# A change to a kernel

A Trainium2 kernel in Tile. Each change is traced through the code before it is run; then its result is given, and at the end why.

## The inputs

From the reference program:

~~~python
kernel_name = 'mk_gnn_preln_d1_gnn_r8_1a2732'
def setup_inputs(seed: int=0):
    np.random.seed(seed)
    _w = jnp.asarray
    def _rec_inputs():
        import jax
        import jax.numpy as jnp
        _gk = jax.random.key(seed)
        x = -0.0001394 + 0.9999 * jax.random.normal(jax.random.fold_in(_gk, 1), (6250, 768), jnp.float32)
        src = jax.random.randint(jax.random.fold_in(_gk, 2), (100000,), 0, 6250, jnp.int32)
        dst = jax.random.randint(jax.random.fold_in(_gk, 3), (100000,), 0, 6250, jnp.int32)
        _o = jnp.argsort(dst, stable=True)
        src = src[_o]
        dst = dst[_o]
        return (x, src, dst)
    x, src, dst = _rec_inputs()
    def _L0_gnn_setup():
        import jax, jax.numpy as jnp
        import numpy as np
        N = 6250
        E = 200000
        IN_DIM = 768
        HID = 256
        OUT_DIM = 768
        HEADS = 4
        NEG_SLOPE = 0.2
        def gat_conv(x, src, dst, W, a_src, a_dst, bias, heads):
            n = x.shape[0]
            h = (x @ W).reshape(n, heads, -1)
            alpha_s = (h * a_src[None]).sum(-1)
            alpha_d = (h * a_dst[None]).sum(-1)
            e = jax.nn.leaky_relu(alpha_s[src] + alpha_d[dst], NEG_SLOPE)
            m = jax.ops.segment_max(e, dst, num_segments=n)
            e = jnp.exp(e - m[dst])
            denom = jax.ops.segment_sum(e, dst, num_segments=n)
            alpha = e / (denom[dst] + 1e-16)
            out = jax.ops.segment_sum(h[src] * alpha[:, :, None], dst, num_segments=n)
            return out.reshape(n, -1) + bias
        key = jax.random.key(seed)
        ks = jax.random.split(key, 12)
        C1 = HID // HEADS
        x = jax.random.normal(ks[0], (N, IN_DIM), dtype=jnp.float32)
        edge_index = jax.random.randint(ks[1], (2, E), 0, N, dtype=jnp.int64)
        sc = lambda f: 1.0 / np.sqrt(f)
        W1 = jax.random.normal(ks[2], (IN_DIM, HEADS * C1), jnp.float32) * sc(IN_DIM)
        a_src1 = jax.random.normal(ks[3], (HEADS, C1), jnp.float32) * sc(C1)
        a_dst1 = jax.random.normal(ks[4], (HEADS, C1), jnp.float32) * sc(C1)
        b1 = jnp.zeros((HEADS * C1,), jnp.float32)
        W2 = jax.random.normal(ks[5], (HID, HID), jnp.float32) * sc(HID)
        a_src2 = jax.random.normal(ks[6], (1, HID), jnp.float32) * sc(HID)
        a_dst2 = jax.random.normal(ks[7], (1, HID), jnp.float32) * sc(HID)
        b2 = jnp.zeros((HID,), jnp.float32)
        Wm1 = jax.random.normal(ks[8], (HID, HID), jnp.float32) * sc(HID)
        bm1 = jnp.zeros((HID,), jnp.float32)
        Wm2 = jax.random.normal(ks[9], (HID, OUT_DIM), jnp.float32) * sc(HID)
        bm2 = jnp.zeros((OUT_DIM,), jnp.float32)
        return {'x': x, 'edge_index': edge_index, 'W1': W1, 'a_src1': a_src1, 'a_dst1': a_dst1, 'b1': b1, 'W2': W2, 'a_src2': a_src2, 'a_dst2': a_dst2, 'b2': b2, 'Wm1': Wm1, 'bm1': bm1, 'Wm2': Wm2, 'bm2': bm2}
    _L0_gnn_all = _L0_gnn_setup()
    _L0_gnn_in = {k: v for k, v in _L0_gnn_all.items() if k in ('W1', 'a_src1', 'a_dst1', 'b1', 'W2', 'a_src2', 'a_dst2', 'b2', 'Wm1', 'bm1', 'Wm2', 'bm2')}
    del _L0_gnn_all
    return {'x': x, 'src': src, 'dst': dst, 'L0_gnn_W1': _L0_gnn_in['W1'], 'L0_gnn_a_src1': _L0_gnn_in['a_src1'], 'L0_gnn_a_dst1': _L0_gnn_in['a_dst1'], 'L0_gnn_b1': _L0_gnn_in['b1'], 'L0_gnn_W2': _L0_gnn_in['W2'], 'L0_gnn_a_src2': _L0_gnn_in['a_src2'], 'L0_gnn_a_dst2': _L0_gnn_in['a_dst2'], 'L0_gnn_b2': _L0_gnn_in['b2'], 'L0_gnn_Wm1': _L0_gnn_in['Wm1'], 'L0_gnn_bm1': _L0_gnn_in['bm1'], 'L0_gnn_Wm2': _L0_gnn_in['Wm2'], 'L0_gnn_bm2': _L0_gnn_in['bm2']}
~~~

## The kernel

This version passes the check below. Parts that the changes do not touch are left out, as marked.

~~~python
from contextlib import ExitStack
from types import SimpleNamespace
import concourse.bass as bass
import concourse.tile as tile
from concourse import mybir
from concourse.bass import ds
from concourse.masks import make_identity
from concourse._compat import with_exitstack
F32 = mybir.dt.float32
BF16 = mybir.dt.bfloat16
I32 = mybir.dt.int32
AF = mybir.ActivationFunctionType
ALU = mybir.AluOpType
AX = mybir.AxisListType
P = 128
N = 6250
E = 100000
IN_DIM = 768
HID = 256
OUT_DIM = 768
# ... lines 21 to 23 left out
NT = -(-N // P)
NQ = 4 * NT
TPG = 4
NG = NQ
# ... lines 28 to 41 left out
SOON_AT = {2 * g + 1: i for i, g in enumerate(SOON_GROUP)}
SOON_FROM, SOON_HELD = min(SOON), 16
TURNED = [0, 1, *range(29, NT - 1, 3)]
BARE = 8
SHORT = NG - 28
NEXT = [NT - m for m in (8, 7, 7, 6, 6, 5, 5, 4, 4, 3)]
NEXT_GROUP = [16 * i + 11 for i in range(len(NEXT))]
NEXT_AT = {2 * g + 1: i for i, g in enumerate(NEXT_GROUP)}
# ... lines 50 to 61 stand in the diff
                 NT - 4: [374, 375, 376, 378, 379, 381], NT - 3: [381, 381, 382, 384, 385, 387]}.items()})
@with_exitstack
def kernel_body(
    ctx: ExitStack,
# ... lines 66 to 71 stand in the diff
    dst_rows: bass.AP,
    src_rows: bass.AP,
    W1: bass.AP,
    a1: bass.AP,
    b12: bass.AP,
    W2: bass.AP,
    W2T: bass.AP,
    A2: bass.AP,
    Wm1: bass.AP,
    bm1: bass.AP,
    Wm2: bass.AP,
    bm2: bass.AP,
    out: bass.AP,
):
    nc = tc.nc
    KI = IN_DIM // P
    KH = HID // P
    def pool(name, bufs, **kw):
        return ctx.enter_context(tc.tile_pool(name=name, bufs=bufs, **kw))
    const = pool("const", 1)
    dram = pool("dram", 1, space=bass.MemoryType.DRAM)
    edges_stack = ExitStack()
    ps = edges_stack.enter_context(tc.tile_pool(name="ps", bufs=2, space=bass.MemoryType.PSUM))
    def bcast(src, n, off=0):
        return bass.AP(tensor=src.tensor, offset=src.offset + off, ap=[[0, P], [1, n]])
    nc.scalar.preload_act_table_set("natural_log_exp_and_others")
    ident = const.tile([P, P], F32, name="ident")
    make_identity(nc, ident)
# ... lines 100 to 114 left out
    both_ps = ps.tile([P, 4 * P], F32, name="iota_ps", bufs=1)
# ... lines 116 to 140 left out
    RW = {1: 4 * (HID // 4 + 1), 2: HID + 2}
# ... lines 142 to 147 left out
    def with_scores(ps, wp, W, WT, A, K, H, name):
        loaded = weights_in(wp, WT, A, K, H, name)
        w = wp.tile([P, K, HID + 2 * H], F32, name=name)
        nc.sync.dma_start(w[:, :, :HID], W.rearrange("(k p) f -> p k f", p=P))
        scores_in(ps, w, *loaded, K, H)
        return w
    def weights_in(wp, WT, A, K, H, name):
        a = wp.tile([P, KH, 2 * H], F32, name=f"{name}a")
        nc.scalar.dma_start(a, A.rearrange("(j p) h -> p j h", p=P))
        wt = wp.tile([P, KH, K * P], F32, name=f"{name}T")
        nc.sync.dma_start(wt, WT.rearrange("(j p) f -> p j f", p=P))
        return wt, a
    def scores_in(ps, w, wt, a, K, H, tag="e", bufs=None):
        nc.vector.tensor_copy(w[:, :, HID:], scores(ps, wt, a, K, H, tag, bufs))
    def scores(ps, wt, a, K, H, tag, bufs):
        p = ps.tile([P, K, 2 * H], F32, name="aps", tag=tag, **({"bufs": bufs} if bufs else {}))
# ... lines 164 to 176 left out
    def load_x(xp, i):
        n = min(P, N - i * P)
        t = xp.tile([P, IN_DIM], F32, name="xt", tag="xt")
# ... lines 180 to 189 left out
    def edge_places(ones):
        dst_i = ones.tile([P, NET], I32, name="dst_i")
        dri = ones.tile([NCH, CH], I32, name="dri")
        for to, of in ((src_i, src_cols), (dst_i, dst_cols), (dri, dst_rows)):
            nc.sync.dma_start(to, of)
            for _ in range(4):
                yield
        for k in range(2):
            soon_places(k)
            yield
        nc.sync.dma_start(bT12.rearrange("p l k -> p (l k)"), b12)
        yield
        b = ones.tile([P, OUT_DIM // P], F32, name="b")
        with nc.allow_non_contiguous_dma(reason="768 numbers"):
            nc.sync.dma_start(b, bm2.rearrange("(p k) -> p k", p=P))
        yield
        for _ in range(13):
            yield
        drm = ones.tile([NCH, CH], BF16, name="drm")
        nc.scalar.activation(dst_f, dst_i, AF.Copy)
        yield
        for d, to in ((dst_i, dcol), (dri, drm)):
            nc.vector.tensor_scalar(d, d, PAD_DST | P - 1, None, ALU.bitwise_and)
            yield
            nc.scalar.activation(to, d, AF.Copy)
            yield
        nc.sync.dma_start(dmod_d, drm)
        bp = ones.tile([P, 3, OUT_DIM // P], BF16, name="bp")
        rest = ones.tile([P, 2, OUT_DIM // P], F32, name="brest")
        in_parts(nc.vector, [bp[:, k] for k in range(3)], b, rest[:, 0], rest[:, 1])
        yield
# ... lines 221 to 223 left out
    bT = {layer: bT12[:, layer - 1] for layer in (1, 2)}
    gp = edges_stack.enter_context(tc.tile_pool(name="gathered", bufs=AHEAD + 2))
# ... lines 226 to 228 left out
    bm2_d = dram.tile([3, OUT_DIM], BF16, name="bm2_d")
    half_free = {1: [], 2: []}
    def rows_in(layer):
        return gp.tile([P, TPG, max(TW.values())], F32, name="G")[:, :, :TW[layer]]
    def pair_in(layer):
        if half_free[layer]:
            return half_free[layer].pop()
        G = rows_in(layer)
        half_free[layer].append(G[:, 2:])
# ... lines 238 to 248 left out
    def soon_places(k):
        step, n = TPG * (SOON_GROUP[2] - SOON_GROUP[0]), len(SOON[k::2])
        assert all(b - a == step // TPG for a, b in zip(SOON_GROUP, SOON_GROUP[2:]))
        first = 2 * soon_pair[k]
        of = src_i[:, first:first + step * n].rearrange("p (n s) -> p n s", s=step)[:, :, :2]
        ok = soon_ok[:, k, :n]
        nc.vector.tensor_tensor(ok, of, soon_end[:, k, :n].unsqueeze(2).to_broadcast([P, n, 2]), ALU.is_lt)
        nc.vector.tensor_tensor(soon_i[:, k, :n], of, ok, ALU.mult)
    def soon_rows(there):
        for i in range(len(SOON)):
            if SOON[i] == there:
                soon_G[i] = pair_in(1)
                for t in range(2):
                    nc.gpsimd.indirect_dma_start(
                        out=soon_G[i][:, t], out_offset=None, in_=table[1][:there * P],
                        in_offset=bass.IndirectOffsetOnAxis(ap=soon_i[:, i % 2, i // 2, t:t + 1], axis=0))
    def soon_away(held):
        for i in list(soon_G)[:max(len(soon_G) - held, 0)]:
            nc.sync.dma_start(soon_d[i], soon_G.pop(i).rearrange("p t c -> p (t c)"))
# ... lines 268 to 273 left out
    def soon_hits(pool, k):
        i, t = divmod(k, 2)
# ... lines 276 to 282 left out
    def present(pool, ok):
        d = pool.tile([P, P], F32, name="present", bufs=2)
        nc.scalar.activation(d, ident, AF.Copy, scale=ok)
        return d
    def soon_missing(pool, G, k):
        if 0 <= k < 2 * len(SOON):
            i, t = divmod(k, 2)
            there, hit = SOON[i], soon_hit.pop(k)
            assert not any(T in renewed for T in range(there, NT))
            d = present(pool, soon_ok[:, i % 2, i // 2, t:t + 1])
            soon_p[k] = ps.tile([P, NW[1]], F32, name="missing1", tag="n")
# ... lines 294 to 297 left out
    def soon_whole(G, k):
        if 0 <= k < 2 * len(SOON):
            i, t = divmod(k, 2)
            nc.scalar.activation(G[soon_pair[i] // 2][:, 2 + t, :NW[1]], soon_p.pop(k), AF.Copy)
# ... lines 302 to 306 left out
    def next_places(i):
        of = src_i[:, 2 * next_pair[i]:2 * next_pair[i] + 2]
        nc.vector.tensor_scalar(next_ok[:, i], of, float(NEXT[i] * P), None, ALU.is_lt)
        nc.vector.tensor_tensor(next_i[:, i], of, next_ok[:, i], ALU.mult)
    def next_rows():
        for i, there in enumerate(NEXT):
            next_G[i] = pair_in(2)
            for t in range(2):
                nc.gpsimd.indirect_dma_start(
                    out=next_G[i][:, t], out_offset=None, in_=table[2][:there * P],
                    in_offset=bass.IndirectOffsetOnAxis(ap=next_i[:, i, t:t + 1], axis=0))
    def next_away():
        for i in range(len(NEXT)):
            nc.sync.dma_start(next_d[i], next_G.pop(i))
# ... lines 321 to 334 left out
    def next_missing(pool, i, t):
        there, hit = NEXT[i], next_hit.pop((i, t))
        d = present(pool, next_ok[:, i, t:t + 1])
        next_p[i, t] = ps.tile([P, NW[2]], F32, name="missing2", tag="parts", bufs=1)
# ... lines 339 to 342 left out
    def next_whole(G, i, t):
        nc.scalar.activation(G[next_pair[i] // 2][:, 2 + t, :NW[2]], next_p.pop((i, t)), AF.Copy)
    def next_steps(g, pool, G):
        for i, at in enumerate(NEXT_GROUP):
            if g == max(at - 12, 0):
                next_back(pool, i)
                next_sources(pool, i)
            for t in range(2):
                first = at - 7 + 4 * t
                if g == first - 1:
                    next_hits(pool, i, t)
                if g == first:
                    next_missing(pool, i, t)
                if g == first + 2:
                    next_whole(G, i, t)
    edges_stack.enter_context(tc.manual_schedule())
    with tc.tile_pool(name="w1p", bufs=1) as wp, tc.tile_pool(name="x1", bufs=6) as xp, \
            tc.tile_pool(name="wk1", bufs=3) as wk, tc.tile_pool(name="once", bufs=1) as ones:
        xs, xTs, means, cents, rs = {}, {}, {}, {}, {}
        def fetch_x(i):
            xs[i], _ = load_x(xp, i)
        def fetch_xT(i):
            if i in TURNED:
                return
            xTs[i] = xp.tile([P, KI, P], F32, name="xTt")
            nc.sync.dma_start(xTs[i], xT[i].rearrange("p (k n) -> p k n", k=KI))
        def moments(i):
            xt = xs[i] if i in TURNED else xs.pop(i)
            stats = wk.tile([P, 2, nc.vector.BN_STATS_DIM], F32, name="stats")
            for j in range(2):
                nc.vector.bn_stats(stats[:, j], xt[:, j * 384:(j + 1) * 384])
# ... lines 374 to 380 left out
        def spread_means(i):
            mv, rstd = means[i]
            if i in TURNED:
# ... lines 384 to 386 left out
                half = KI // 2
# ... lines 388 to 393 left out
            m_ps = ps.tile([P, P], F32, name="mean_ps", tag="n")
            nc.tensor.transpose(m_ps, mv[:, 0:1].to_broadcast([P, P]), ident)
            means[i] = m_ps, rstd
        def centre(i):
            m_ps, rstd = means.pop(i)
# ... lines 399 to 519 left out
    def prepare(wk, layer, H):
        win = wk.tile([P, NG + 4, 3 * H if layer == 1 else 1], BF16 if layer == 1 else F32, name="win")
        own = wk.tile([P, NT, H], F32, name="own")
        with tc.tile_pool(name=f"prep{layer}", bufs=1) as tmp:
            return prepared(tmp, layer, H, win, own)
    def prepared(wk, layer, H, win, own):
        s, d = sd[layer][:, :, :H], sd[layer][:, :, H:]
        rho = wk.tile([P, NT, H], F32, name="rho")
        nc.scalar.activation(rho, d, AF.Exp, scale=SLOPE - 1.0)
# ... lines 529 to 540 left out
        for q in range(4):
            r = slice(32 * q, 32 * q + 32)
            to = win[r, q:q + NG].rearrange("p (n j) k -> p n j k", j=4)
            of = pv[r].to_broadcast([32, NT, 4, win.shape[2]])
# ... lines 545 to 573 left out
    def layer_edges(layer, H, node, pre, matched, pre_pool):
        C = HID // H
        with tc.tile_pool(name=f"eg{layer}", bufs=6) as eg, \
                tc.tile_pool(name=f"hw{layer}", bufs=4 if layer == 1 else 11) as hwp, \
                tc.tile_pool(name=f"sum{layer}", bufs=4) as sums, \
                tc.tile_pool(name=f"sm{layer}", bufs=4) as sm:
            G, hot, e_ps, o_ps = {}, {}, {}, {}
            parts = {}
            if layer == 1:
                bank = ps.tile([P, 4 * P], F32, name="factors", tag="factors", bufs=1)
                factors, rest_ps = bank[:, :2 * 16 * 3 * H], bank[:, 2 * 16 * 3 * H:]
                factors = factors.rearrange("p (s t k) -> p s t k", s=2, t=16)
# ... lines 586 to 590 left out
            def gather(g):
                if not 0 <= g < NG:
                    return
                at = SOON_AT if layer == 1 else NEXT_AT
# ... lines 595 to 609 left out
            def make_mask(u):
# ... lines 611 to 614 left out
                at = u % 4 * 8 * P
                nc.scalar.activation(mask[u][:, a:b], drow[u // 4][:, at + a:at + b], AF.Abs,
                                     bias=less_p)
# ... lines 618 to 640 left out
            def met(t):
                (_, _, a, _), (_, at, _, b) = ranges(t)
                return slice(a, at + b)
            def parts_out(t):
                if t >= NT:
                    return
                to = sm.tile([P, 16, 3 * H], F32, name="parts_sb", bufs=3)
                nc.scalar.activation(to[:, met(t)], parts[t][:, met(t)], AF.Copy)
                parts[t] = to
            def join(t):
                if t >= NT:
                    return
                e_ps[t] = factors[:, t % 2]
                nc.vector.tensor_reduce(
                    e_ps[t][:, met(t), :H],
                    parts.pop(t)[:, met(t)].rearrange("p t (h k) -> p t h k", k=3), AX.X, ALU.add)
            def group(g, first, n, one_by_one=False):
                of = slice(first, min(first + n, tiles(g)[-1] + 1))
                if of.start >= of.stop:
                    return
                n, u = of.stop - of.start, g // 2
                Gg = G[g][:, of]
                if layer == 1:
                    e1, e2 = Gg[:, :, RW[1]:RW[1] + 4], Gg[:, :, RW[1] + 4:NW[1]]
                    at = TPG * (g % 4) + first
                    rho, v, w = (e_ps[g // 4][:, at:at + n, k * H:(k + 1) * H] for k in range(3))
                    nc.vector.tensor_mul(v, e2, rho)
                    nc.vector.tensor_max(w, v, e1)
                    hw = hwp.tile([P, TPG, H, C + 1], F32, name="hw")
                    nc.vector.tensor_mul(
                        hw[:, of], Gg[:, :, :RW[1]].rearrange("p t (h c) -> p t h c", h=H),
                        w.unsqueeze(3).to_broadcast([P, n, H, C + 1]))
                else:
                    row, e1, e2 = node.rho_row(u), Gg[:, :, HID:HID + 1], Gg[:, :, HID + 2:NW[2]]
                    step = 1 if one_by_one else 2
                    for k in range(of.start, of.stop, step):
                        m = min(step, of.stop - k)
                        for i in range(k, k + m):
                            nc.vector.tensor_scalar(u_ps[:, i % 2], row, e2[:, i - first], e1[:, i - first],
                                                    ALU.mult, ALU.max)
                        at = k % 2
                        nc.vector.tensor_mul(hot[g][:, k:k + m], hot[g][:, k:k + m], u_ps[:, at:at + m])
                begins = u not in o_ps
                if begins:
                    o_ps[u] = ps.tile([P, RW[layer]], F32, name="o_ps", tag="o", bufs=3)
                order = list(range(of.start, of.stop))
                if layer == 2 and n == TPG:
                    order = order[2:] + order[:2]
                for k in order:
                    r = (hw[:, k].rearrange("p h c -> p (h c)") if layer == 1 else
                         Gg[:, k - first, :RW[2]])
                    nc.tensor.matmul(o_ps[u], hot[g][:, k], r, start=(begins and k == order[0]),
                                     stop=(g % 2 == 1 and of.stop == tiles(g)[-1] + 1 and k == order[-1]))
# ... lines 694 to 698 left out
            done, run, late, begun = {}, {}, [], {}
            def take_sum(u):
                acc = sums.tile([P, RW[layer]], F32, name="acc")
                if u == 0:
                    nc.vector.tensor_copy(acc, o_ps.pop(u))
                else:
                    nc.vector.scalar_tensor_tensor(acc, run[0], keep[:, u % 2:u % 2 + 1],
                                                   o_ps.pop(u), ALU.mult, ALU.add)
                for Q in (2 * u - 1, 2 * u):
                    t, q = divmod(Q, 4)
                    if not 0 <= t < NT - 1:
                        continue
                    if q == 0:
                        done[t] = sums.tile([P, RW[layer]], F32, name="sum", bufs=3)
                    r = slice(32 * q, 32 * q + 32)
                    nc.scalar.activation(done[t][r], acc[r], AF.Copy)
                    if q == 3:
                        late.append(node.steps(t, done.pop(t)))
# ... lines 717 to 722 left out
            def gather_up(u):
                if u == NU - 1:
                    late.append(node.steps(NT - 1, None, run[0], o_ps.pop(u)))
# ... lines 726 to 729 left out
            def advance(g, half=0):
                if layer == 2:
                    for step in list(late):
                        at = STEPS_AT[begun[step]]
                        while at and at[0] <= 2 * g + half:
                            at.pop(0)
                            next(step, 0)
                        if not at:
                            late.remove(step)
                    return
                for _ in range(2 if NG - 4 <= g < NG - 2 else 1):
# ... lines 741 to 770 left out
            def last_pairs():
                idle_ps = ps.tile([P, 4 * P], F32, name="idle_ps", tag="o", bufs=3)
                def stay_warm(n):
                    for _ in range(n):
# ... lines 775 to 789 left out
                last = node.steps(NT - 1, None, run[0], o_ps.pop(NU - 1))
                for of in (last, last, before, last, before, before, last):
                    next(of, 0)
# ... lines 793 to 798 left out
            for g in range(NG):
                t, j = divmod(g, 4)
# ... lines 801 to 804 left out
                if g == NG - 2:
                    at_end.append(g)
# ... lines 807 to 815 left out
                if taken_up(2 * g) is not None:
# ... lines 817 to 836 left out
                if layer == 1:
                    for i, at in enumerate(SOON_GROUP):
                        for k, hits_at in ((2 * i, at - (8 if at <= SHORT else 6)), (2 * i + 1, at - (5 if at <= SHORT else 4))):
# ... lines 840 to 845 left out
                        if g == at - 13:
# ... lines 847 to 860 left out
                if taken_up(2 * g + 1) is not None:
                    gather_up(taken_up(2 * g + 1))
                hot.pop(g, None)
# ... lines 864 to 869 left out
    def turn(o, p):
        for j in range(KH):
            nc.tensor.transpose(p[:, j], o[:, j * P:(j + 1) * P], ident)
    def straighten(wk, layer, p):
        rT = wk.tile([P, KH, P], F32, name="rT")
        for j in range(KH):
            nc.scalar.activation(rT[:, j], p[:, j], AF.Relu, bias=bT[layer][:, j:j + 1])
        return rT
    with tc.tile_pool(name="w2p", bufs=1) as wp, tc.tile_pool(name="wk2", bufs=2) as wk:
        soon_away(SOON_HELD // 2)
        w2 = wp.tile([P, KH, HID + 2], F32, name="w2")
        nc.sync.dma_start(w2[:, :, :HID], W2.rearrange("(k p) f -> p k f", p=P))
        w2_in = weights_in(wp, W2T, A2, KH, 1, "w2")
        class Node1:
# ... lines 884 to 888 left out
            def keep_own(self, own, rest_ps):
                n = 0
                for to in (own_ps, rest_ps):
                    m = min(NT - n, to.shape[1] // 4)
                    to = to[:, :4 * m].rearrange("p (n h) -> p n h", h=4)
                    nc.vector.tensor_copy(to, own[:, n:n + m])
                    self.own.extend(to[:, k] for k in range(m))
# ... lines 896 to 905 left out
            def steps(self, t, sum_, most=None, last=None):
                C = HID // 4
                if most is None:
                    if not at_end:
                        yield from rest(10 if t < NT - 5 else 2)
# ... lines 911 to 919 left out
                p = ps.tile([P, KH, P], F32, name="tp", tag="n")
                turn(o, p)
                yield from rest(4)
                rT = straighten(wk, 1, p)
                h_ps = ps.tile([P, HID + 2], F32, name="h_ps", tag="n")
                for k in range(KH):
                    nc.tensor.matmul(h_ps, rT[:, k], w2[:, k], start=(k == 0), stop=(k == KH - 1))
                yield from rest(4)
                renewed.add(t)
# ... lines 929 to 934 left out
        with tc.tile_pool(name="rows", bufs=2) as layer1.rows, \
                tc.tile_pool(name="masks", bufs=6) as layer1.masks, tc.tile_pool(name="pre1", bufs=1) as pre:
            pre1 = prepare(pre, 1, 4)
            layer_edges(1, 4, Node1(), pre1,
                        lambda: scores_in(ps, w2, *w2_in, KH, 1, "parts", 1), pre)
    with tc.tile_pool(name="wmp", bufs=1) as wp, tc.tile_pool(name="x3", bufs=3) as xp, \
            tc.tile_pool(name="wk3", bufs=2) as wk, tc.tile_pool(name="pre2", bufs=1) as pre:
        wm1 = wp.tile([P, KH, HID], F32, name="wm1")
        wm2 = wp.tile([P, KH, OUT_DIM], F32, name="wm2")
# ... lines 944 to 949 stand in the diff
        rho_d = dram.tile([NU, P], F32, name="rho_d")
        def matched():
            vars(pre2).update(vars(prepare(pre, 2, 1)))
            turned = ps.tile([NU, P], F32, name="rho_t", tag="n")
            nc.tensor.transpose(turned, pre2.win[:, 2:NG + 2:2, 0], ident)
            rho_t = pre.tile([NU, P], F32, name="rho_t")
            nc.scalar.activation(rho_t, turned, AF.Copy)
            nc.scalar.dma_start(rho_d, rho_t)
            node2.fetch_rho(0)
            nc.scalar.dma_start(wm1, Wm1.rearrange("(k p) f -> p k f", p=P))
# ... lines 960 to 965 stand in the diff
            bad = ok.tile([P, 4], F32, name="bad")
            rel, far = wbase.rearrange("p g t -> p (g t)"), dst_f
            nc.vector.tensor_sub(rel, dst_f, rel)
            nc.vector.tensor_reduce(flags[:, 2:3], rel, AX.X, ALU.min)
            nc.vector.tensor_scalar(far, dst_f, float(N), -float(PAD_DST), ALU.is_ge, ALU.mult)
            nc.vector.tensor_add(far, rel, far)
            nc.vector.tensor_reduce(flags[:, 3:4], far, AX.X, ALU.max)
# ... lines 973 to 975 left out
            n_ps = ps.tile([1, 4], F32, name="n_ps", tag="n")
            nc.tensor.matmul(n_ps, ones_c, bad, start=True, stop=True)
            n_sb = ok.tile([1, 1], F32, name="n_sb")
            nc.vector.tensor_reduce(n_sb, n_ps, AX.X, ALU.add)
            nc.vector.tensor_scalar(bad_i, n_sb, 1.0, None, ALU.min)
        def start_y(s, y_ps=None, last=False):
            if y_ps is None and last:
                y_ps = ps.tile([P, half], F32, name="y_ps", tag="o", bufs=3)
            elif y_ps is None:
# ... lines 985 to 992 stand in the diff
                    self.rho[k] = pre.tile([P, 8, P], F32, name="rho_rows", bufs=2)
                    nc.scalar.dma_start(self.rho[k][:, :n].rearrange("p u n -> p (u n)"),
# ... lines 995 to 1000 stand in the diff
                    n = N - i * P
                    for a, b in runs(n):
                        nc.sync.dma_start(both[a:b, 0], x[i * P + a:i * P + b])
                    self.xs[i] = both[:, 0], n
                    return
                nc.sync.dma_start(both.rearrange("p s f -> p (s f)"), x2[i // 2])
# ... lines 1007 to 1014 stand in the diff
                if t == 6:
                    pre2.is_bad = nc.values_load(bad_i, min_val=0, max_val=1)
# ... lines 1017 to 1022 stand in the diff
                    nc.vector.scalar_tensor_tensor(all_, kept[t][:, :RW[2]], pre2.own[:, t], sum_,
                                                   ALU.mult, ALU.add)
                else:
                    mine = mine_ps[:, :RW[2]]
                    nc.vector.tensor_scalar(mine, kept[t][:, :RW[2]], pre2.own[:, t], None, ALU.mult)
                    nc.vector.tensor_add(all_, mine, sum_)
                return all_
            def steps(self, t, sum_, most=None, last=None):
                n = min(P, N - t * P)
                if most is None:
# ... lines 1033 to 1035 left out
                    nc.vector.tensor_add(all_, most, last)
                rden = wk.tile([P, 1], F32, name="rden")
                nc.vector.reciprocal(rden, all_[:, HID + 1:])
                yield 1
                o = wk.tile([P, HID], F32, name="o")
                nc.scalar.activation(o, all_[:, :HID], AF.Copy, scale=rden)
                p = ps.tile([P, KH, P], F32, name="tp", tag="parts", bufs=1)
                turn(o, p)
# ... lines 1044 to 1099 stand in the diff
                if t < NT - 2:
                    yield 1
                y_ps = start_y(0)
                if t == NT - 2:
                    yield 1
# ... lines 1105 to 1118 stand in the diff
        layer_edges(2, 1, node2, pre2, matched, pre)
    edges_stack.close()
    with tc.If(pre2.is_bad):
        general(ctx, tc, locals())
def general(ctx, tc, v):
    nc = tc.nc
    KH = HID // P
    const, dram, bcast, ident, sd, table = (
        v[k] for k in ("const", "dram", "bcast", "ident", "sd", "table"))
    NTP = NT + 1
    RWG = 4 * (HID // 4 + 1)
    with ExitStack() as own:
        def pool(name, bufs, **kw):
            return own.enter_context(tc.tile_pool(name=name, bufs=bufs, **kw))
        keepp = pool("gen", 1)
        sm = pool("gsm", 1)
        wk = pool("gwk", 1)
        ps = pool("gps", 2, space=bass.MemoryType.PSUM)
        gdram = pool("gdram", 1, space=bass.MemoryType.DRAM)
# ... lines 1138 to 1143 left out
        first = keepp.tile([P, NTP], F32, name="gfirst")
        nc.gpsimd.iota(first, pattern=[[P, NTP]], base=0, channel_multiplier=0,
# ... lines 1146 to 1148 left out
        with tc.tile_pool(name="gonce", bufs=1) as ones:
# ... lines 1150 to 1167 left out
        nc.sync.dma_start(lohi, bass.AP(tensor=lohi_d.tensor, offset=lohi_d.offset,
# ... lines 1169 to 1174 left out
        with nc.allow_non_contiguous_dma(reason="four numbers a node"):
# ... lines 1176 to 1183 left out
        def chunk(layer, H, c, b):
            C = HID // H
            idx = sm.tile([P, TPC], I32, name="idx")
            nc.sync.dma_start(idx, v["src_cols"][:, ds(c * TPC, TPC)])
            di = sm.tile([P, TPC], I32, name="di")
            nc.sync.dma_start(di, v["dst_cols"][:, ds(c * TPC, TPC)])
# ... lines 1190 to 1192 left out
            G = wk.tile([P, TPC, TWl], F32, name="G", tag="G")
            for t in range(TPC):
                nc.gpsimd.indirect_dma_start(
                    out=G[:, t], out_offset=None, in_=table[layer],
                    in_offset=bass.IndirectOffsetOnAxis(ap=idx[:, t:t + 1], axis=0))
            if layer == 1:
                sc = sm.tile([P, TPC, 4], F32, name="sc")
                for t in range(TPC):
                    nc.gpsimd.indirect_dma_start(
                        out=sc[:, t], out_offset=None, in_=scores_d,
                        in_offset=bass.IndirectOffsetOnAxis(ap=idx[:, t:t + 1], axis=0))
# ... lines 1204 to 1207 left out
            s_ps = ps.tile([P, P], F32, name="s_ps", tag="tp")
            nc.tensor.transpose(s_ps[:H * TPC], s_in.rearrange("p h t -> p (h t)"), ident)
# ... lines 1210 to 1214 left out
            nc.scalar.dma_start(drow, bcast(dstf_d[ds(c, 1)], CH))
            base = sm.tile([P, 1], F32, name="base")
            nc.vector.tensor_copy(base, first[:, ds(b, 1)])
            nid = sm.tile([P, 2], F32, name="nid")
            nc.vector.tensor_scalar(nid, pidx, base, None, ALU.add)
# ... lines 1220 to 1229 left out
            top = sm.tile([P, 2, H], F32, name="top")
            junk = wk.tile([P, CH], F32, name="junk", tag="junk")
            for h in range(H):
                S = wk.tile([P, CH], F32, name="S", tag="S")
                nc.sync.dma_start(S, bcast(s_d, CH, h * CH))
                for w in range(2):
                    nc.vector.tensor_tensor_reduce(
                        out=junk, in0=pen[:, w], in1=S, scale=1.0, scalar=-BIG,
                        op0=ALU.add, op1=ALU.max, accum_out=top[:, w, h:h + 1])
            was = sm.tile([P, 2, 2, H], F32, name="was")
            nc.vector.tensor_copy(was, st[:, ds(b, 2), :, :H])
            new = sm.tile([P, 2, H], F32, name="new")
            nc.vector.tensor_max(new, was[:, :, 0], top)
# ... lines 1243 to 1250 left out
            nc.vector.tensor_copy(st[:, ds(b, 2), 0, :H], new)
# ... lines 1252 to 1255 left out
            e_ps = ps.tile([P, TPC, 2, H], F32, name="e_ps", tag="mm")
# ... lines 1257 to 1278 left out
            nc.vector.tensor_mul(
                kept[:, :, :n].rearrange("p w (h c) -> p w h c", h=H),
                acc[:, ds(b, 2), :n].rearrange("p w (h c) -> p w h c", h=H),
                fade.unsqueeze(3).to_broadcast([P, 2, H, C + 1]))
            for w in range(2):
                o_ps = ps.tile([P, RWG], F32, name="o_ps", tag="o")
# ... lines 1285 to 1289 left out
            nc.vector.tensor_copy(acc[:, ds(b, 2), :n], kept[:, :, :n])
        def edges(layer, H):
            with tc.For_i(0, NCH) as c:
                lo = nc.values_load(lohi[:, ds(c, 1), 0], min_val=0, max_val=NT - 1)
                hi = nc.values_load(lohi[:, ds(c, 1), 1], min_val=0, max_val=NT - 1)
                with tc.For_i(lo, hi + 1, 2) as b_any:
                    chunk(layer, H, c, nc.s_assert_within(b_any, 0, NT - 1))
        def turned(layer, H, i):
            C = HID // H
            av = acc[:, ds(i, 1), :H * (C + 1)].rearrange("p t (h c) -> p (t h) c", h=H)
            den = sm.tile([P, H], F32, name="den")
            nc.vector.tensor_scalar(den, av[:, :, C], 1e-16, None, ALU.add)
# ... lines 1302 to 1306 left out
            p = ps.tile([P, KH, P], F32, name="tp", tag="tp")
            for j in range(KH):
                nc.tensor.transpose(p[:, j], o[:, j * P:(j + 1) * P], ident)
            rT = wk.tile([P, KH, P], F32, name="rT")
            for j in range(KH):
                nc.scalar.activation(rT[:, j], p[:, j], AF.Relu, bias=v["bT"][layer][:, j:j + 1])
            return rT
        keep_nodes(1, 4)
        edges(1, 4)
        w2 = v["with_scores"](ps, keepp, v["W2"], v["W2T"], v["A2"], KH, 1, "gw2")
        with tc.For_i(0, NT) as i:
            rT = turned(1, 4, i)
            h_ps = ps.tile([P, HID + 2], F32, name="h_ps", tag="mm")
            for k in range(KH):
                nc.tensor.matmul(h_ps, rT[:, k], w2[:, k], start=(k == 0), stop=(k == KH - 1))
# ... lines 1322 to 1324 left out
            nc.sync.dma_start(table[2][ds(i * P, P)], row)
            nc.scalar.activation(sd[2][:, ds(i, 1)], h_ps[:, HID:].unsqueeze(1), AF.Copy)
        keep_nodes(2, 1)
        edges(2, 1)
        wm1 = keepp.tile([P, KH, HID], F32, name="gwm1")
        nc.sync.dma_start(wm1, v["Wm1"].rearrange("(k p) f -> p k f", p=P))
        wm2 = keepp.tile([P, KH, OUT_DIM], F32, name="gwm2")
        nc.sync.dma_start(wm2, v["Wm2"].rearrange("(k p) f -> p k f", p=P))
        bm1c = keepp.tile([P, KH], F32, name="gbm1c")
        with nc.allow_non_contiguous_dma(reason="256 numbers"):
            nc.sync.dma_start(bm1c, v["bm1"].rearrange("(k p) -> p k", p=P))
# ... lines 1336 to 1342 stand in the diff
            rT = turned(2, 1, i)
            m_ps = ps.tile([P, KH, P], F32, name="m_ps", tag="mm")
            for j in range(KH):
                for k in range(KH):
                    nc.tensor.matmul(m_ps[:, j], wm1[:, k, j * P:(j + 1) * P], rT[:, k],
                                     start=(k == 0), stop=(k == KH - 1))
            mT = wk.tile([P, KH, P], F32, name="mT")
            for j in range(KH):
                nc.scalar.activation(mT[:, j], m_ps[:, j], AF.Relu, bias=bm1c[:, j:j + 1])
            y = wk.tile([P, 2, half], F32, name="y")
            for s in range(2):
                y_ps = ps.tile([P, half], F32, name="y_ps", tag="e")
                for j in range(KH):
# ... lines 1356 to 1363 stand in the diff
    import numpy as np
    import concourse.bacc as bacc
    from concourse.bass_utils import run_bass_kernel_spmd
    pads = (LEAD, EP - LEAD - E)
    src = np.pad(np.asarray(inputs["src"]), pads)
    dst = np.pad(np.asarray(inputs["dst"]), pads, constant_values=PAD_DST)
    f = {k[len("L0_gnn_"):]: np.asarray(a) for k, a in inputs.items() if k.startswith("L0_gnn_")}
    def by_head(*vectors):
        H, C = vectors[0].shape
        a = np.zeros((H * C, len(vectors) * H), np.float32)
        for k, vec in enumerate(vectors):
            for h in range(H):
                a[h * C:(h + 1) * C, k * H + h] = vec[h]
        return a
    x = np.asarray(inputs["x"])
    arrays = {
# ... lines 1380 to 1385 stand in the diff
        "dst_cols": np.ascontiguousarray(dst.reshape(-1, P).T),
        "dst_rows": dst.reshape(NCH, CH),
        "src_rows": src.reshape(NET // 2, 2 * P),
        "W1": f["W1"], "a1": np.concatenate([f["a_src1"], f["a_dst1"]]).reshape(4, P).T,
        "b12": np.stack([f["b1"], f["b2"]]).reshape(2 * HID // P, P).T,
        "W2": f["W2"], "W2T": np.ascontiguousarray(f["W2"].T),
        "A2": by_head(f["a_src2"], f["a_dst2"]),
        "Wm1": f["Wm1"], "bm1": f["bm1"], "Wm2": f["Wm2"], "bm2": f["bm2"],
    }
    arrays = {f"in_{name}": np.ascontiguousarray(a) for name, a in arrays.items()}
    nc = bacc.Bacc("TRN2", target_bir_lowering=False, num_devices=1,
                   dynamic_dma_scratch_size=4096)
    args = [nc.dram_tensor(name, a.shape, mybir.dt.from_np(a.dtype), kind="ExternalInput").ap()
            for name, a in arrays.items()]
    args.append(nc.dram_tensor("out_0", (N, OUT_DIM), F32, kind="ExternalOutput").ap())
# ... lines 1401 to 1404 stand in the diff
~~~

## The check

Each version is built for the chip and then run in the instruction-level simulator with its race detector on. The run must end, and the outputs must be finite and agree with the reference within bounds. A version can fail by a data race, a semaphore race, a deadlock, NaN or inf, wrong values, a read of memory that it has not written, or a refusal by the build. The simulator fills memory that was never written with NaN and refuses most reads of bytes that still belong to an earlier tile. Tile gives a tile its slot at its first write; tiles of one tag take their slots in the order in which the code first writes them, while other ready work may be reordered; a deadlock over slots is found when the kernel is built. The race detector takes semaphore waits and drains, with what follows from them, as order. Queue order serves between TensorE's matmuls and transposes, except in the row-tile case below; on another engine it does not order a compute instruction's write after an earlier compute instruction's read, whatever the distance. It also counts as data races, when nothing orders them, two engines on one PSUM bank and 32-partition quadrant, reads included; two matmuls from different row tiles of one tiling mode into one bank and quadrant; and two Pool instructions in which different Q7 cores both read or both write the same 16 partitions, the cores being counted from each operand's start partition. A wait on an engine's compute instruction covers its earlier compute instructions. Most reads of SBUF or PSUM bytes last written under another tensor's name are refused, padding included.

## Change 1, to the kernel above

~~~diff
--- before.py
+++ after.py
@@ -50,12 +50,15 @@
 NEXT_FROM = min(NEXT)
 UP_AT = {4 * u + 11: u for u in range(NU - 16)}
 UP_AT.update(zip((338, 341, 344, 348, 351, 355, 358, 362, 366, 370, 373, 377, 380, 384), range(NU - 16, NU - 2)))
-PAIRED = NT - 13
-STEPS_AT = {t: [8 * t + 19 + k for k in ((1, 2, 5) if t % 2 == 0 else (1, 2, 5, 6, 10, 11, 16, 17, 19, 24, 25))]
-            for t in range(PAIRED)}
-STEPS_AT.update({NT - 13: [308, 309, 312, 317, 323, 326, 329], NT - 12: [316, 317, 320, 324, 325, 328, 331]})
+QUADS = (NT - 13) // 4
+TOP = 4 * QUADS
+FETCH_AT = dict(zip((TOP + 4, TOP + 5, TOP + 6, TOP + 8, TOP + 9, TOP + 10), range(TOP, NT - 1, 2)))
+STEPS_AT = {t: [8 * t + 19 + k for k in (
+    (1, 2, 5) if t % 4 < 3 else (1, 2, 5, 6, 7, 11, 12, 14, 16, 18, 19, 20, 21, 23, 24, 25, 26, 28, 30))]
+            for t in range(TOP)}
+STEPS_AT.update({NT - 13: [308, 309, 312, 317, 330, 333, 336], NT - 12: [316, 317, 320, 325, 332, 335, 338],
+                 NT - 11: [324, 325, 328, 331, 337, 340, 343]})
 STEPS_AT.update({t: at[:4] + at[3:] for t, at in {
-                 NT - 11: [324, 325, 328, 331, 334, 337],
                  NT - 10: [332, 333, 336, 339, 342, 344], NT - 9: [339, 340, 343, 345, 348, 351],
                  NT - 8: [345, 346, 349, 352, 355, 358], NT - 7: [352, 353, 356, 359, 361, 364],
                  NT - 6: [359, 360, 362, 365, 368, 371], NT - 5: [367, 368, 370, 373, 375, 378],
@@ -66,6 +69,7 @@
     tc: tile.TileContext,
     x: bass.AP,
     x2: bass.AP,
+    x4: bass.AP,
     xT: bass.AP,
     src_cols: bass.AP,
     dst_cols: bass.AP,
@@ -944,6 +948,7 @@
         bm1c = wp.tile([P, KH], F32, name="bm1c")
         bm2r = wp.tile([3, OUT_DIM], BF16, name="bm2r")
         ones_r = wp.tile([3, P], BF16, name="ones_r")
+        bm2c = wp.tile([P, OUT_DIM // P], F32, name="bm2c")
         half = OUT_DIM // 2
         pre2 = SimpleNamespace()
         bad_i = const.tile([1, 1], I32, name="bad_i")
@@ -960,6 +965,7 @@
             nc.scalar.dma_start(wm2, Wm2.rearrange("(k p) f -> p k f", p=P))
             with nc.allow_non_contiguous_dma(reason="256 numbers"):
                 nc.scalar.dma_start(bm1c, bm1.rearrange("(k p) -> p k", p=P))
+                nc.scalar.dma_start(bm2c, bm2.rearrange("(c p) -> p c", p=P))
             nc.scalar.dma_start(bm2r, bm2_d)
             nc.vector.memset(ones_r, 1.0)
         def hold(ok):
@@ -985,8 +991,11 @@
                 y_ps = ps.tile([P, half], F32, name="y_ps", tag="n")
             nc.tensor.matmul(y_ps, ones_r, bm2r[:, s * half:(s + 1) * half], start=True, stop=False)
             return y_ps
+        def top_out(q, c):
+            return bass.AP(tensor=out.tensor, offset=out.offset + (q * OUT_DIM + c * P) * 4 * P,
+                           ap=[[4 * P, P], [1, 4 * P]])
         class Node2:
-            xs, rho, pairs = {}, {}, {}
+            xs, rho = {}, {}
             def fetch_rho(self, k):
                 n = min(8, NU - 8 * k)
                 if n > 0:
@@ -995,6 +1004,11 @@
                                         bcast(rho_d, n * P, 8 * k * P))
             def rho_row(self, u):
                 return self.rho[u // 8][:, u % 8]
+            def fetch4(self, k):
+                of = xp.tile([P, 3, 4 * P], F32, name="x4t", tag="xt")
+                nc.sync.dma_start(of.rearrange("p c n -> p (c n)"), x4[k])
+                for c in range(3):
+                    self.xs[k // 2, k % 2 * 3 + c] = of[:, c]
             def fetch(self, i):
                 both = xp.tile([P, 2, IN_DIM], F32, name="xt", tag="xt")
                 if i == NT - 1:
@@ -1007,8 +1021,11 @@
                 for k in range(2):
                     self.xs[i + k] = both[:, k], P
             def prefetch(self, t):
-                if t % 2 and t < NT - 1:
-                    self.fetch(t - 1)
+                if t in FETCH_AT:
+                    self.fetch(FETCH_AT[t])
+                q, at = divmod(t - 5, 4)
+                if at in (0, 2) and 0 <= q < QUADS:
+                    self.fetch4(2 * q + at // 2)
                 if t == 3:
                     with tc.tile_pool(name="ok", bufs=1) as ok:
                         hold(ok)
@@ -1017,6 +1034,35 @@
             def ahead(self, t):
                 if t == NT - 2:
                     self.fetch(NT - 1)
+            def four(self, q, rT):
+                m_ps, mT, y_ps = [], [], {}
+                for j in range(KH):
+                    yield 1
+                    m_ps.append(ps.tile([P, 4 * P], F32, name="m_ps", tag=("factors", "n")[j], bufs=1 + j))
+                    for k in range(KH):
+                        nc.tensor.matmul(m_ps[j], wm1[:, k, j * P:(j + 1) * P], rT[:, k],
+                                         start=(k == 0), stop=(k == KH - 1))
+                for j in range(KH):
+                    yield 1
+                    mT.append(wk.tile([P, 4 * P], F32, name="mT", bufs=4))
+                    nc.scalar.activation(mT[j], m_ps[j], AF.Relu, bias=bm1c[:, j:j + 1])
+                def products(c):
+                    y_ps[c] = ps.tile([P, 4 * P], F32, name="y_ps", tag="n")
+                    for j in range(KH):
+                        nc.tensor.matmul(y_ps[c], wm2[:, j, c * P:(c + 1) * P], mT[j],
+                                         start=(j == 0), stop=(j == KH - 1))
+                def leave(c):
+                    y = wk.tile([P, 2 * half], F32, name="y")[:, :4 * P]
+                    nc.vector.scalar_tensor_tensor(y, y_ps.pop(c), bm2c[:, c:c + 1], self.xs.pop((q, c)),
+                                                   ALU.add, ALU.add)
+                    nc.sync.dma_start(top_out(q, c), y)
+                for c, done in ((0, None), (1, None), (None, 0), (2, None), (None, 1), (3, None), (None, 2),
+                                (4, None), (None, 3), (5, None), (None, 4), (None, 5)):
+                    yield 1
+                    if done is None:
+                        products(c)
+                    else:
+                        leave(done)
             def whole(self, t, sum_):
                 all_ = wk.tile([P, RW[2]], F32, name="all_")
                 if t == NT - 1:
@@ -1044,56 +1090,40 @@
                 if t == NT - 1:
                     y_pss = [start_y(s, last=True) for s in range(2)]
                 yield 1
-                nodes = 2 if t < PAIRED else 1
-                if t < PAIRED and t % 2:
-                    rT = self.pairs.pop(t - 1)
-                else:
-                    rT = wk.tile([P, KH, nodes, P], F32, name=f"rT{nodes}")
+                nodes, at = (4, t % 4) if t < TOP else (1, 0)
+                if at == 0:
+                    self.rT = wk.tile([P, KH, 4 * P], F32, name="rT")
+                rT = self.rT
                 for j in range(KH):
-                    nc.scalar.activation(rT[:, j, t % nodes], p[:, j], AF.Relu, bias=bT[2][:, j:j + 1])
-                if t < PAIRED and t % 2 == 0:
-                    self.pairs[t] = rT
+                    nc.scalar.activation(rT[:, j, at * P:at * P + P], p[:, j], AF.Relu, bias=bT[2][:, j:j + 1])
+                if at < nodes - 1:
                     return
-                if nodes == 2:
-                    yield 1
-                m_ps = ps.tile([P, KH, nodes, P], F32, name="m_ps", tag="factors", bufs=1)
+                if nodes == 4:
+                    yield from self.four(t // 4, rT)
+                    return
+                m_ps = ps.tile([P, KH, P], F32, name="m_ps", tag="factors", bufs=1)
                 for j in range(KH):
                     for k in range(KH):
-                        nc.tensor.matmul(m_ps[:, j], wm1[:, k, j * P:(j + 1) * P], rT[:, k],
+                        nc.tensor.matmul(m_ps[:, j], wm1[:, k, j * P:(j + 1) * P], rT[:, k, :P],
                                          start=(k == 0), stop=(k == KH - 1))
                 yield 1
-                mT = wk.tile([P, KH, nodes, P], F32, name=f"mT{nodes}")
+                mT = wk.tile([P, 4 * P], F32, name="mT", bufs=4)[:, :KH * P].rearrange("p (j n) -> p j n", j=KH)
                 for j in range(KH):
                     nc.scalar.activation(mT[:, j], m_ps[:, j], AF.Relu, bias=bm1c[:, j:j + 1])
-                def product(y_ps, s, j, i=0):
-                    nc.tensor.matmul(y_ps, mT[:, j, i], wm2[:, j, s * half:(s + 1) * half],
+                def product(y_ps, s, j):
+                    nc.tensor.matmul(y_ps, mT[:, j], wm2[:, j, s * half:(s + 1) * half],
                                      start=False, stop=(j == KH - 1))
-                def add_x(y, y_ps, s, xt):
-                    nc.vector.tensor_add(y[:n, s], y_ps[:n], xt[:n, s * half:(s + 1) * half])
+                def add_x(y, y_ps, s):
+                    nc.vector.tensor_add(y[:n, s], y_ps[:n], self.xs[t][0][:n, s * half:(s + 1) * half])
                 def y_tile():
                     return wk.tile([P, 2, half], F32, name="y")
-                if nodes == 2:
-                    for i in range(2):
-                        yield 1
-                        at, y = t - 1 + i, y_tile()
-                        xt, _ = self.xs.pop(at)
-                        y_pss = [start_y(s) for s in range(2)]
-                        for j in range(KH):
-                            for s in range(2):
-                                product(y_pss[s], s, j, i)
-                        for s in range(2):
-                            yield 1
-                            add_x(y, y_pss[s], s, xt)
-                        nc.sync.dma_start(out[at * P:at * P + n], y.rearrange("p s f -> p (s f)"))
-                    return
-                xt, n = self.xs.pop(t)
-                y = y_tile()
                 if t == NT - 1:
+                    y = y_tile()
                     for j in range(KH):
                         for s in range(2):
                             product(y_pss[s], s, j)
                     for s in range(2):
-                        add_x(y, y_pss[s], s, xt)
+                        add_x(y, y_pss[s], s)
                         for a, b in runs(n):
                             nc.scalar.dma_start(out[t * P + a:t * P + b, s * half:(s + 1) * half], y[a:b, s])
                     return
@@ -1105,14 +1135,15 @@
                 for j in range(KH):
                     product(y_ps, 0, j)
                 yield 1
-                add_x(y, y_ps, 0, xt)
+                y = y_tile()
+                add_x(y, y_ps, 0)
                 start_y(1, y_ps)
                 product(y_ps, 1, 0)
                 if t == NT - 2:
                     yield 1
                 product(y_ps, 1, 1)
                 yield 1
-                add_x(y, y_ps, 1, xt)
+                add_x(y, y_ps, 1)
                 nc.sync.dma_start(out[t * P:t * P + n], y[:n].rearrange("p s f -> p (s f)"))
         node2 = Node2()
         next_rows()
@@ -1336,7 +1367,7 @@
         bm2b = keepp.tile([P, OUT_DIM], F32, name="gbm2b")
         nc.sync.dma_start(bm2b, bcast(v["bm2"], OUT_DIM))
         half = OUT_DIM // 2
-        def finish(i, first, n):
+        def finish(i, first, n, to=None):
             xt = wk.tile([P, OUT_DIM], F32, name="gx")
             nc.sync.dma_start(xt[:n], v["x"][first])
             nc.vector.tensor_add(xt[:n], xt[:n], bm2b[:n])
@@ -1356,8 +1387,23 @@
                     nc.tensor.matmul(y_ps, mT[:, j], wm2[:, j, s * half:(s + 1) * half],
                                      start=(j == 0), stop=(j == KH - 1))
                 nc.vector.tensor_add(y[:n, s], y_ps[:n], xt[:n, s * half:(s + 1) * half])
-            nc.sync.dma_start(v["out"][first], y[:n].rearrange("p s f -> p (s f)"))
-        with tc.For_i(0, NT - 1) as i:
+            if to is None:
+                nc.sync.dma_start(v["out"][first], y[:n].rearrange("p s f -> p (s f)"))
+                return
+            yT = wk.tile([P, OUT_DIM // P, P], F32, name="yT")
+            for c in range(OUT_DIM // P):
+                p = ps.tile([P, P], F32, name="yt_ps", tag="mm")
+                nc.tensor.transpose(p, y.rearrange("p s f -> p (s f)")[:, c * P:(c + 1) * P], ident)
+                nc.vector.tensor_copy(yT[:, c], p)
+            for c in range(OUT_DIM // P):
+                nc.sync.dma_start(to[c], yT[:, c])
+        top = v["out"][:TOP * P].rearrange("n f -> (n f)").rearrange("(q c p n) -> q c p n", c=OUT_DIM // P, p=P, n=4 * P)
+        with tc.For_i(0, QUADS) as q:
+            for k in range(4):
+                finish(q * 4 + k, ds((q * 4 + k) * P, P), P,
+                       [top[ds(q, 1), c, :, k * P:(k + 1) * P].rearrange("q p n -> (q p) n")
+                        for c in range(OUT_DIM // P)])
+        with tc.For_i(TOP, NT - 1) as i:
             finish(i, ds(i * P, P), P)
         finish(NT - 1, slice((NT - 1) * P, N), N - (NT - 1) * P)
 def kernel(**inputs):
@@ -1380,6 +1426,7 @@
         "x": x,
         "x2": np.pad(x, ((0, (NT + 1) // 2 * 2 * P - N), (0, 0))).reshape(-1, 2, P, IN_DIM)
                 .transpose(0, 2, 1, 3).reshape(-1, P, 2 * IN_DIM),
+        "x4": x[:TOP * P].reshape(QUADS, 4 * P, 2, 3, P).transpose(0, 2, 4, 3, 1).reshape(2 * QUADS, P, -1),
         "xT": np.pad(x, ((0, NT * P - N), (0, 0))).reshape(NT, P, IN_DIM // P, P)
                 .transpose(0, 3, 2, 1).reshape(NT, P, IN_DIM),
         "src_cols": np.ascontiguousarray(src.reshape(-1, P).T),
@@ -1401,4 +1448,6 @@
     with tile.TileContext(nc) as tc:
         kernel_body(tc, *args)
     r = run_bass_kernel_spmd(nc, [arrays], core_ids=[0])
-    return r.results[0]["out_0"]
+    y = r.results[0]["out_0"]
+    top = y[:TOP * P].reshape(QUADS, OUT_DIM, 4 * P).transpose(0, 2, 1).reshape(TOP * P, OUT_DIM)
+    return np.concatenate([top, y[TOP * P:]])
~~~

### Trace

1. The diff by hunk. NT = 49, so QUADS = 9 and TOP = 36.
- Constants: `PAIRED` goes; `QUADS`, `TOP`, `FETCH_AT` come; `STEPS_AT` is rewritten for t < 36 and t = 36 to 38.
- New argument and host array `x4`.
- New tile `bm2c` [128, 6] in `wmp`, loaded in `matched()`.
- `top_out`: a DRAM pattern on `out`.
- `fetch4` and `prefetch`: tag `xt` of `x3` (3 slots).
- `four`: PSUM tags `factors` (1 slot) and `n` (2 slots), SBUF tags `mT` (4 slots) and `y` (2 slots).
- `steps`: `rT` becomes [128, 2, 512], held in `self.rT`; `y_tile()` and the lookup of `self.xs` move later.
- `general`: `yT`, `yt_ps` on tag `mm`, a loop over quads.
- Host: the top rows are transposed back.

2. Layouts. Entry [k, p, c·512+n] of `x4` is x[q·512+n, (h·3+c)·128+p] with k = 2q+h. `fetch4` files it under `(k // 2, k % 2 * 3 + c)`, which is feature block 0 to 5. `y_ps[c]` takes `wm2[:, j, c * P:(c + 1) * P]` as stationary, so its partitions are features c·128+p, and `"(c p) -> p c"` gives `bm2c[p, c]` = bm2[c·128+p]. `top_out` starts at (768q+128c)·512 with partition step 512, which is row 128c+p of `reshape(QUADS, OUT_DIM, 4 * P)`. The last write, q = 8, c = 5, ends at 6912·512 = 3,538,944 = 4608·768, the end of the top rows. `x4` follows `x2` in both the signature and the dictionary. All indices agree.

3. Number of steps. `advance` calls `next(step, 0)` once per entry of `STEPS_AT`. For t%4 = 3, `steps` yields twice before the Relu, and `four` yields 2+2+12 = 16 times: 18 yields, 19 calls, and the tuple has 19 entries. For t%4 < 3: 2 yields, 3 calls, 3 entries. For t = 36 to 46: 2+1+1+1+1 = 6 yields, 7 calls; t = 36 to 38 list seven, and `at[:4] + at[3:]` makes seven of six. Every output DMA is traced.

4. Timeline. With B = 32q+43, tile 4q+3 runs: Relu B+5, m0 B+6, m1 B+7, mT0 B+11, mT1 B+12, P0 14, P1 16, L0 18, P2 19, L1 20, P3 21, L2 23, P4 24, L3 25, P5 26, L4 28, L5 30. Tile 4q+4 has its Relu at B+13, 4q+5 at B+21, 4q+6 at B+29. Is `self.rT` replaced under the quad? `at == 0` allocates at B+13, after `four` received its `rT` at B+5. For t ≥ 36 each tile allocates and uses `rT` within one call. With 2 slots, quad q+1's write waits on quad q−1's matmuls at B−25, traced earlier. No tile reads another quad's `rT`.

5. Tag `n`, 2 slots. Allocations run m1, y0, y1, y2 … y5. m1 is freed by mT1 at B+12, before y1 at B+16. y2 (19) needs L0 (18), y3 (21) L1 (20), y4 (24) L2 (23), y5 (26) L3 (25). The next m1 at B+39 follows L5 at B+30. For q = 8, B = 299: L4 at 327, L5 at 329. Tile 36 calls `start_y(0)` at 330 and frees at 336; tile 37 holds 332 to 338; tile 38 takes a slot at 337 (36 freed at 336) and holds to 343; tile 39 at 339 (37 freed at 338) to 344; tile 40 at 345 to 351; 41 at 352. Never three are live. `next_missing` in layer 2 uses tag `parts`, not `n`.

6. Tag `factors`, 1 slot. m0 lives B+6 to B+11, for q = 8 from 305 to 310. Tile 36 writes `m_ps` at 312 and its Relu reads at 317; tile 37 at 320 to 325; 38 at 328 to 331; 39 at 336 to 339; 40 at 343 to 345. The intervals are disjoint. [128, 512] float32 is 2 KiB, one bank, the size that `bank` and the old two-node `m_ps` already had.

7. PSUM rules. The Trainium skill, PSUM — Partial Sum Buffer, limits a matmul output to 512 float32 columns, says `first_mm` clears the bits of the whole bank, and allows a VectorE instruction one tensor input from PSUM. Each new group has 512 columns, its own tile, and `start` on its first matmul with nothing between. In `leave`, `y_ps` is the only PSUM tensor; `bm2c[:, c:c + 1]` is an SBUF pointer scalar and the x slice is SBUF, both starting at partition 0. Each tile has one reading engine: ScalarE for `m_ps`, VectorE for `y_ps`.

8. Tags `mT` and `y`. Quad 8's two `mT` live until P5 at 325. Tile 36 takes the third at 317, tile 37 the fourth at 325, tile 38 at 331 reuses a quad slot. At 339 tiles 37, 38 and 39 at most are live. For `y`, both shapes are 3072 bytes; `leave` writes and sends only `[:, :4 * P]`. Tile 36's `y` lives 333 to 336, 37's 335 to 338, 38's 340 to 343, 39's 342 to 344: two at most, which the moved `y_tile()` ensures.

9. Tag `xt`, 3 slots, both shapes 6144 bytes. Fetch order: t = 4q+5 first half of q, t = 4q+7 second half; at the end 37, 39 (quad 8), then 40 (tiles 36, 37), 41 (38, 39), 42 (40, 41), 44, 45, 46. All starts are even, so `x2[i // 2]` is right. The call of `prefetch(t)` is left out. Is a key read before it is filed? L0 at B+18 needs prefetch(4q+5), L3 at B+25 prefetch(4q+7), and 333 needs prefetch(40); read as the edge loop's t = g//4, these come at 8t = B−3, B+13 and 320, in time. Slots under that reading: the fetch at B+13 follows L5 of q−1 at B−2. At 320 the two halves of quad 8 are live and the third slot is free. At 328 the first half is free (L2 at 322). At 336 the second is free (329). At 352, 360 and 368 the pairs freed at 338, 344 and 358 give way. `fetch(NT - 1)` needs pair 42/43 freed, at 371; the call of `ahead` is left out. No fetch on the sync queue waits on a later step.

10. `bm2c` is loaded in `matched()` beside `bm1c`; its first read is L0 at step 61, after mT0 reads `bm1c` at 54. The tile's dependency orders the read after the DMA.

11. Space. Per partition, `rT` goes from 2·(2048+1024) = 6144 to 2·4096 = 8192, `mT` from 6144 to 4·2048 = 8192, and `bm2c` is 24 bytes: about 4 KiB more. The total needs omitted sizes and cannot be formed.

12. `general`. It is built even when not taken. `yT` adds 3 KiB, and `yt_ps` reuses tag `mm`, each tile copied out before the second next transpose. `top[ds(q, 1), c, :, k * P:(k + 1) * P]` matches step 2's layout with 512-byte runs; tile 4q+k ≤ 35. `acc[:, ds(i, 1)]` takes the expression `q * 4 + k`. The printed lines show no illegal operand.

13. Forecast. No fault follows from the printed lines. The riskiest new access is L3's read of `self.xs.pop((q, c))` with the three `xt` slots near tile 36, closed by `self.fetch4(2 * q + at // 2)` and the `FETCH_AT` spacing, subject to the omitted call. A refusal for space from the 4 KiB growth ranks next. A pass is expected.

Verdict before the run: it passes the check (chance of passing: 66 in 100).

### Result

The version passed the check. It also gave the right result on a Trainium2 chip.

## Why change 1 passed

A near version deadlocked:

~~~text
DeadlockException: Deadlock detected!
Tile x4t_15746 (needed by I-15747, InstDMACopy from kernel.py::1008) is waiting for a slot of tag 'xt' of pool 'x3' (bufs=3); all of that tag's slots are held by x4t_15457, xt_15455, xt_15744.
Tile y_15910 (needed by I-15911, InstTensorScalarPtr from kernel.py::1055) is waiting for a slot of tag 'y' (without tag= or offset=, a tile's tag is its name) of pool 'wk3' (bufs=2); all of that tag's slots are held by y_15826, y_15866.
[cut]
~~~

From that version to this one:

~~~diff
--- before.py
+++ after.py
@@ -53,4 +53,5 @@
 QUADS = (NT - 13) // 4
 TOP = 4 * QUADS
+FETCH_AT = dict(zip((TOP + 4, TOP + 5, TOP + 6, TOP + 8, TOP + 9, TOP + 10), range(TOP, NT - 1, 2)))
 STEPS_AT = {t: [8 * t + 19 + k for k in (
     (1, 2, 5) if t % 4 < 3 else (1, 2, 5, 6, 7, 11, 12, 14, 16, 18, 19, 20, 21, 23, 24, 25, 26, 28, 30))]
@@ -1021,6 +1022,6 @@
                     self.xs[i + k] = both[:, k], P
             def prefetch(self, t):
-                if t >= TOP and t % 2 and t < NT - 1:
-                    self.fetch(t - 1)
+                if t in FETCH_AT:
+                    self.fetch(FETCH_AT[t])
                 q, at = divmod(t - 5, 4)
                 if at in (0, 2) and 0 <= q < QUADS:
@@ -1113,14 +1114,15 @@
                     nc.tensor.matmul(y_ps, mT[:, j], wm2[:, j, s * half:(s + 1) * half],
                                      start=False, stop=(j == KH - 1))
-                def add_x(y, y_ps, s, xt):
-                    nc.vector.tensor_add(y[:n, s], y_ps[:n], xt[:n, s * half:(s + 1) * half])
-                xt, n = self.xs.pop(t)
-                y = wk.tile([P, 2, half], F32, name="y")
+                def add_x(y, y_ps, s):
+                    nc.vector.tensor_add(y[:n, s], y_ps[:n], self.xs[t][0][:n, s * half:(s + 1) * half])
+                def y_tile():
+                    return wk.tile([P, 2, half], F32, name="y")
                 if t == NT - 1:
+                    y = y_tile()
                     for j in range(KH):
                         for s in range(2):
                             product(y_pss[s], s, j)
                     for s in range(2):
-                        add_x(y, y_pss[s], s, xt)
+                        add_x(y, y_pss[s], s)
                         for a, b in runs(n):
                             nc.scalar.dma_start(out[t * P + a:t * P + b, s * half:(s + 1) * half], y[a:b, s])
@@ -1134,5 +1136,6 @@
                     product(y_ps, 0, j)
                 yield 1
-                add_x(y, y_ps, 0, xt)
+                y = y_tile()
+                add_x(y, y_ps, 0)
                 start_y(1, y_ps)
                 product(y_ps, 1, 0)
@@ -1141,5 +1144,5 @@
                 product(y_ps, 1, 1)
                 yield 1
-                add_x(y, y_ps, 1, xt)
+                add_x(y, y_ps, 1)
                 nc.sync.dma_start(out[t * P:t * P + n], y[:n].rearrange("p s f -> p (s f)"))
         node2 = Node2()
~~~

The tightest place is tag `xt` of `x3`, with 3 slots, where the quads hand over to the single tiles. The rule comes from the check's terms, the message and the kernel's `tc.manual_schedule()`: a tile takes its slot at its first write, and where each engine must issue its instructions in the order written, a slot wait that depends on work queued behind it is a deadlock found at build, so no program results.

In the near version `self.fetch(t - 1)` ran at t = 37 and 39, each just before `fetch4` of a half of quad 8. That asks for four tiles. The message fits: xt_15455 (tiles 36, 37), x4t_15457 (first half) and xt_15744 (tiles 38, 39) hold the slots, and x4t_15746 (second half) waits.

The first half is freed by `leave(2)`, likely I-15911, which waits for a `y` slot. Likely y_15826 and y_15866 belong to `leave(0)` and `leave(1)`, whose stores `nc.sync.dma_start(top_out(q, c), y)` stand behind the blocked load I-15747 on the sync queue.

`FETCH_AT` moves the pair fetches to t = 40, 41, 42, 44, 45, 46. With `prefetch(t)` taken at 8t (its call is left out), the fetch at 320 finds the third slot free, and those at 328 and 336 follow `leave(2)` at 322 and `leave(5)` at 329. The lookup `self.xs[t][0]` moves into `add_x` because tile 36 passes the old lookup at 317, before its fetch.

The trace in hindsight. Step 9 decided it: the count of `xt` slots at 320, 328 and 336, which step 13 named as the riskiest place.

Step 8 is false in "which the moved `y_tile()` ensures": a slot is given at the first write, `add_x(y, y_ps, 0)`, at 333 for tile 36 wherever the tile() call stands.

Step 9 rested on the left-out calls of `prefetch` and `ahead` and guessed 8t; the pass settles that keys are filed in time and that the slots suffice. Step 11 could not form the total; the build settles that the 4120 added bytes fit. Step 12's quad loop in `general` was built but likely not run on these inputs.

To carry over. When a change makes two kinds of load share one pool tag, count the live tiles at the handover between them against `bufs`. Under `tc.manual_schedule()`, check that no load waits for a slot whose release needs a store queued behind it on the same DMA queue.
